# A change to a kernel

A Trainium2 kernel in raw Bass. Each change is traced through the code before it is run; then its result is given, and at the end why.

## The inputs

From the reference program:

~~~python
kernel_name = 'mk_seq_preln_d1_jaxref_r4_43890f'
_drawn_inputs = setup_inputs
def setup_inputs(seed: int=0):
    np.random.seed(seed)
    _w = jnp.asarray
    def _L0_attn_setup():
        import jax, jax.numpy as jnp
        import numpy as np
        HEADS = 32
        key = jax.random.key(seed)
        ks = jax.random.split(key, 5)
        H = 1024
        B, S = (2, 512)
        w_scale = 1.0 / np.sqrt(H)
        return {'x': jax.random.normal(ks[0], (B, S, H), dtype=jnp.float32), 'attn_qkvw': jax.random.normal(ks[1], (H, 3 * H), dtype=jnp.float32) * w_scale, 'attn_qkvb': jax.random.normal(ks[2], (3 * H,), dtype=jnp.float32) * 0.02, 'attn_ow': jax.random.normal(ks[3], (H, H), dtype=jnp.float32) * w_scale, 'attn_ob': jax.random.normal(ks[4], (H,), dtype=jnp.float32) * 0.02}
    _L0_attn_in = _L0_attn_setup()
    def _L0_ffn_setup():
        import jax, jax.numpy as jnp
        import numpy as np
        D = 1024
        F = 2752
        B, S = (4, 512)
        key = jax.random.key(seed)
        k_x, k_g, k_u, k_d = jax.random.split(key, 4)
        scale = 0.02
        return {'x': jax.random.normal(k_x, (B, S, D), dtype=jnp.float32), 'W_gate': jax.random.normal(k_g, (F, D), dtype=jnp.float32) * scale, 'W_up': jax.random.normal(k_u, (F, D), dtype=jnp.float32) * scale, 'W_down': jax.random.normal(k_d, (D, F), dtype=jnp.float32) * scale}
    _L0_ffn_in = _L0_ffn_setup()
    _d = {'L0_attn_x': _L0_attn_in['x'], 'L0_attn_attn_qkvw': _L0_attn_in['attn_qkvw'], 'L0_attn_attn_qkvb': _L0_attn_in['attn_qkvb'], 'L0_attn_attn_ow': _L0_attn_in['attn_ow'], 'L0_attn_attn_ob': _L0_attn_in['attn_ob'], 'L0_ffn_W_gate': _L0_ffn_in['W_gate'], 'L0_ffn_W_up': _L0_ffn_in['W_up'], 'L0_ffn_W_down': _L0_ffn_in['W_down']}
    _x0 = _d['L0_attn_x']
    _d['L0_attn_x'] = jax.random.normal(jax.random.fold_in(jax.random.key(seed), 1), (2, 1024, 1024), dtype=_x0.dtype)
    del _x0
    return _d
def setup_inputs(seed=0):
    import zlib
    import numpy as np
    out = dict(_drawn_inputs(seed))
    spreads = {}
    factors = {'L0_attn_attn_qkvb': 2.756, 'L0_attn_attn_ob': 2.815}
    for name, (base, spread) in spreads.items():
        noise = np.random.default_rng([zlib.crc32(name.encode()), seed]).standard_normal(out[name].shape)
        drawn = base * np.exp(spread * noise) if base else spread * noise
        out[name] = jnp.asarray(drawn.astype(out[name].dtype))
    for name, factor in factors.items():
        out[name] = (out[name] * factor).astype(out[name].dtype)
    return out
~~~

## The kernel

This version passes the check below. Parts that the changes do not touch are left out, as marked.

~~~python
import concourse.bass as bass
from concourse import mybir
from contextlib import ExitStack
B, S, H, HEADS, HD, F = 2, 1024, 1024, 32, 32, 2752
P = 128
KT = H // P
TT = S // P
NF = (F + P - 1) // P
FL = F - (NF - 1) * P
GH = 8
NG = HEADS // GH
ALL = B * HEADS
VW = 66
NPU = 5
LAG = 3
LEAD = 48
PACE = 3
AHEAD = 11
EPS = 1e-5
SCALE = HD ** -0.5
POOL_PL = (1, 4, 7, 10, 13)
NU = NF - 1
CH = NF // 2
AHEAD_G = 5
RING = 7
NW = 3 * NG
FIRST = [(0,), (1,), (2, 3), (4, 5), (6, 7)]
PLACE = [(0, 1, 2, 3, 4, 5, 6), (1, 2, 4, 0, 3, 6, 5)]
def schedule():
    steps, made, later, clock = [], {}, [], [0]
    def step(*s):
        steps.append(s)
        made[s] = clock[0]
    def defer(units, *s):
        later.append([units, s])
    follow = {}
    def due():
        clock[0] += 1
        for d in later:
            d[0] -= 1
        for d in [d for d in later if d[0] <= 0]:
            later.remove(d)
            step(*d[1])
            for units, s in follow.get(d[1][0], lambda *a: ())(*d[1][1:]):
                defer(units, *s)
    def until(*s):
        while s not in made:
            due()
# ... lines 49 to 65 left out
    def paired(n, i):
        for m in (2 * i, 2 * i + 1):
            for g in range(2):
                step("tr", n, m, g)
        step("e", n, i)
        step("bst", n, i)
    def transposed(n, t):
        for g in range(2):
            step("tr", n, t, g)
            step("trh", n, t, g)
            step("trl", n, t, g)
    def norm(i):
        step("norm", i)
        for t in FIRST[i]:
            if t + 4 < TT:
                step("xload", t + 4)
    loads = [0]
    def loaded(i):
        while loads[0] <= min(i, B * NW - 1):
            n = loads[0]
            if n:
                until("wlo", n - 1, 3)
            step("wload", n)
            for q in range(4):
                defer(5 + (4 if n > 2 else 1) * q, "whi", n, q)
            loads[0] += 1
    groups = []
    def bank(rest=1):
        while len(groups) >= 2 and clock[0] < made.get(groups[-2], clock[0]) + rest:
            yield None
    def past(g):
        while g >= 2 and ("ctx", GH * (g - 1) - 1, TT - 1, 1) not in made:
            yield None
    def v_group(g):
        loaded(3 * g + 1)
        until("wlo", 3 * g, 3)
        yield from past(g)
        for t in range(TT):
            yield from v_tile(g, t)
        loaded(3 * g + 2)
    def v_tile(g, t):
        yield from bank()
        for k in range(KT):
            step("v", g, t, k)
            if k == KT - 1:
                groups.append(("vl", g, t))
                defer(2, "vh", g, t)
            yield 1.5
# ... lines 114 to 146 left out
    def turned(t):
        while ("nready", 1, t) not in made:
            yield None
        for g in range(2):
            yield from bank(2)
            step("tr", 1, t, g)
            groups.append(("trl", 1, t, g))
            defer(1, "trh", 1, t, g)
            yield 2
        if t + 5 < TT:
            defer(2, "nload", 1, t + 5)
    def second_batch():
        defer(5, "nload", 1, 4)
        yield from turned(2)
        loaded(NW + 1)
        yield from past(NG)
        for t in range(TT):
            yield from v_tile(NG, t)
            if t + 3 < TT:
                yield from turned(t + 3)
        loaded(NW + 2)
        yield from qk_chunk(KT, 0)
        yield from qk_chunk(KT, 1)
    def project(b):
# ... lines 171 to 176 left out
        for t in range(TT):
# ... lines 178 to 196 left out
            if b == 1:
# ... lines 198 to 205 left out
                    if t < 4:
                        for m in (2 * t, 2 * t + 1):
                            defer(1, "nload", 2, m)
                elif t == 5:
                    for m in range(2):
                        step("bload", 0, m)
                    step("gin", 0)
                    step("gs", 0)
                    defer(6, "bsp", 0, 0)
                    defer(7, "bload", 0, 2)
                    defer(9, "gsp", 0, 0)
                    defer(11, "bsp", 0, 1)
                    defer(12, "bload", 0, 3)
                elif t == 6:
                    defer(1, "gsp", 0, 1)
                    defer(3, "bsp", 0, 2)
                    defer(4, "bload", 0, 4)
                    defer(6, "gsp", 0, 2)
                    defer(8, "gsp", 0, 3)
                    defer(9, "gin", 1)
    def background():
        for b in range(B):
            if b:
                yield from second_batch()
            for c in range(1, KT):
                if c % 2 == 0:
                    yield from v_group(NG * b + c // 2)
                yield from qk_chunk(KT * b + c, 0)
                yield from qk_chunk(KT * b + c, 1)
        yield from project(0)
    def run(steps_of):
        for _ in steps_of:
            due()
    def load_stack(j):
        if j < ALL:
            while ("qk", j // 4, 1, 1, KT - 1) not in made:
                more()
            for what in range(2):
                for half in range(2):
                    until("qkst", j // 4, what, half)
            step("stack", j)
    def scores(j, t, half):
        step("a", j, t, half)
        if t == TT - 1 and half == 1:
            step("mm", j)
            defer(2, "mrow", j)
# ... lines 252 to 276 left out
    for what in range(2):
# ... lines 278 to 281 left out
    def target(s):
        for (s0, w0), (s1, w1) in zip(marks, marks[1:]):
            if s <= s1:
                return w0 + (w1 - w0) * (s - s0) / (s1 - s0)
        return 1e9
    bg, spent = background(), 0
    def more():
        nonlocal spent
        w = next(bg)
        if w is None:
            due()
        else:
            spent += w
        return w
    def fill(s):
        nonlocal spent
        most = spent + 6
        while spent < min(target(s) + 4, most):
            w = next(bg, None)
            if w is None:
                break
            spent += w
# ... lines 304 to 314 left out
    def context(j, t, half):
        if t == 0 and half == 0:
            while ("v", j // GH, TT - 1, KT - 1) not in made:
                more()
            until("vl", j // GH, TT - 1)
        step("ctx", j, t, half)
        if t == TT - 1:
            step("u", j, half)
            if half == 1:
                defer(2, "ust", j)
                if j % 4 == 3:
                    sums.append(j // 4)
    def inverse(c):
        until("ust", 4 * c + 3)
        step("zin", c)
        defer(6 if c < B * KT - 1 else 4, "zinv", c)
# ... lines 331 to 378 left out
def products(u):
    return 3 if u % NF == NU else 7
def operands(u):
    return 2 if u % NF == NU else 7
def feed_forward(step):
# ... lines 384 to 386 left out
    follow = {}
    def then(u, q, *steps):
        follow.setdefault((u, q), []).extend(steps)
    for m in range(3, 7):
        then(0, m - 3, *[("bsp", 0, m)] + [("bload", 0, m + 2)] * (m < 5))
    then(1, 0, ("rstd", 3), ("nload", 3, 0), ("nload", 3, 1))
    for i in range(4):
        then(2 + 2 * i, 0, ("nnorm", 3, 2 * i), ("nnorm", 3, 2 * i + 1))
        then(2 + 2 * i, 3, ("pair", i))
        if i < 3:
            then(2 + 2 * i, 5, ("nload", 3, 2 * i + 2), ("nload", 3, 2 * i + 3))
    then(NU - 2, 0, ("bload", 1, 0), ("bload", 1, 1))
    for m, at_ in enumerate([(NU - 1, 4), (NU - 1, 5), (NU - 1, 6), (NU, 0), (NU, 1), (NF, 0), (NF, 1)]):
        then(*at_, *[("bsp", 1, m)] + [("bload", 1, m + 2)] * (m < 5))
    late = B * NF
    for m in range(2):
        then(late - 5, 2 * m, ("hin", m))
        then(late - 4, 2 * m, ("hsp", m))
    then(late - 3, 0, ("dload", 0), ("dload", 1))
    for f, at_ in enumerate([(late - 2, 2), (late - 2, 3), (late - 2, 4), (late - 2, 5), (late - 2, 6), (late - 1, 0),
                             (late - 1, 0), (late - 1, 1), (late - 1, 1), (late - 1, 1)]):
        then(*at_, ("dsp", f), ("dload", f + 2))
    early = 10
    ready = []
    for i, (u, q) in enumerate(order):
        want = needs[min(i + AHEAD_G, len(order) - 1)]
# ... lines 413 to 443 left out
    visits = B * TT
    for v in range(visits):
        if v == 0:
            for f in range(early, NF):
                step("dsp", f)
                if f + 2 < NF:
                    step("dload", f + 2)
                if f == 12:
                    step("hin", 2)
                if f == 15:
                    step("hsp", 2)
                    step("hin", 3)
            step("yin", 0)
        for c in range(2):
            step("y", v, c)
# ... lines 459 to 469 left out
def of_v(g, t):
    return g * TT + t + 1
def of_qk(c, what, half):
    return (c * 2 + what) * 2 + half + 1
def of_tile(j, t, half):
    return (j * TT + t) * 2 + half + 1
def of_split(i):
    return 4 * (i + 1)
def of_part(c, half):
    return 2 * c + half + 1
def of_tr(n, t, g):
    return (n * TT + t) * 2 + g + 1
def of_norm(n, t):
    return n * TT + t + 1
def of_rstd(n, i=0):
    return i + 1 if n == 0 else len(FIRST) + n
def of_o(n, half):
    return 2 * n + half + 1
def of_product(u, q):
    return u // NF * (7 * NU + 3) + u % NF * 7 + q + 1
def of_operand(u, q):
    return u // NF * (7 * NU + 2) + u % NF * 7 + q + 1
def of_sum(u, n):
    return u // NF * (7 * NU + 2) + u % NF * 7 + n + 1
def of_weights(u, n):
    return u // NF * 4 * NU + u % NF * 4 + n + 1
def of_hidden(u, half):
    return 2 * u + (half if u % NF < NU else 1 - half) + 1
def of_block(b, m):
    return 2 * (7 * b + m + 1)
def of_block_of(b, q):
    return of_block(b, PLACE[b].index(q))
def of_parts(m):
    return 4 * (m // 2) + (4 if m % 2 else 1)
def of_pair(n, i):
    return 4 * (4 * (n - 2) + i + 1)
def of_y(v, c):
    return 2 * v + c + 1
def on_pool(n):
    return n % 16 in POOL_PL and n // 16 < ALL - 1
def pool_lows(n):
    heads = min(n // 16, ALL - 1)
    return heads * len(POOL_PL) + (sum(m < n % 16 for m in POOL_PL) if heads < ALL - 1 else 0)
class Line:
    def __init__(self, engine, sems):
        self.engine, self.sems, self.passed = engine, sems, {}
    def wait_ge(self, name, n):
        if n > self.passed.get(name, 0):
            self.passed[name] = n
            self.engine.wait_ge(self.sems[name], n)
SEMS = ["d_const", "d_w", "g_wh", "v_wl", "p_tr", "a_xh", "v_xl", "v_st", "v_var", "a_sd", "v_rq", "v_n", "d_s", "v_ss",
        "p_v", "a_vh", "v_vl", "p_qk", "a_qh", "v_ql", "d_stg0", "d_stg1", "d_st0", "d_st1", "d_st2",
        "p_a", "v_mx", "v_mm", "p_m", "v_mh", "v_ml", "d_m0", "d_m1", "p_st", "a_p", "a_ph", "g_pl", "v_pl", "p_pv",
        "a_u", "d_u0", "d_u1", "d_z0", "d_z1", "v_r", "d_r0", "d_r1", "d_c0", "d_c1", "g_cs", "a_ch", "v_cl", "d_cs",
        "d_o0", "d_o1", "a_oh", "v_ol", "d_bo", "d_ct0", "d_ct1", "d_ct2", "d_xr0", "d_xr1", "d_xr2", "g_xr", "p_o", "v_o", "v_os",
        "d_ys0", "d_ys1", "d_ys2", "a_e", "v_e", "d_bs", "d_b0", "d_b1", "a_bh", "v_bl", "d_g0", "d_g1", "g_s", "a_gh", "v_gl",
        "p_g", "a_x", "v_po", "a_sl", "v_h", "d_hs0", "d_hs1", "d_d0", "d_d1", "a_dh", "v_dl", "d_h0", "d_h1", "a_hh", "v_hs", "v_hl",
        "p_y", "v_y", "d_yi0", "d_yi1", "d_out0", "d_out1", "v_one"] + [f"d_x{t}" for t in range(4)] + [f"d_n{t}" for t in range(TT)]
def program(nc, x, wqkv, bqkv, wo, bo, wgu, wt, wd, ident, out):
    f32, f32r = mybir.dt.float32, mybir.dt.float32r
    ALU, ACT, AX = mybir.AluOpType, mybir.ActivationFunctionType, mybir.AxisListType
    ctx = ExitStack()
    with ctx:
        s = {name: ctx.enter_context(nc.semaphore(name)) for name in SEMS}
        ps = [ctx.enter_context(nc.psum_tensor(f"ps{i}", [P, 512], f32)) for i in range(8)]
        def sb(name, shape, dt=f32):
            return ctx.enter_context(nc.sbuf_tensor(name, shape, dt))
# ... lines 537 to 549 left out
        def at(name, kb, shape, dt=f32, start=None):
            return nc.alloc_sbuf_tensor_at(name, shape, dt, offset=(zone if start is None else start) + int(1024 * kb))
# ... lines 552 to 576 left out
        eb = at("eb", 48, [P, 7, 4, P])
        bq = [(72, None), (88, None), (104, None)] + [(16 * i, base) for i in range(4)]
        bh = [at(f"bh{q}", kb, [P, 4, 512], f32r, start) for q, (kb, start) in enumerate(bq)]
        bl = [at(f"bl{q}", kb + 8, [P, 4, 512], f32r, start) for q, (kb, start) in enumerate(bq)]
        braw = [at(f"braw{i}", 120 + 8 * i, [P, 4, 512]) for i in range(2)]
        graw = [at(f"graw{i}", 16 + 8 * i, [P, 2, KT, P]) for i in range(2)]
        gh = [at(f"gh{i}", (32, 36, 40, 8, 12, 0, 4)[i], [P, 4, P], f32r) for i in range(RING)]
        gl = [at(f"gl{i}", (34, 38, 42, 10, 14, 2, 6)[i], [P, 4, P], f32r) for i in range(RING)]
        gs = [[at(f"gs{i}_{n}", (136, 141)[i] + 2 * n, [P, 4, P]) for n in range(2)] for i in range(2)]
        gx, gu, gy, gz = (at(f"g{n}", kb, [P, 512]) for n, kb in zip("xuyz", (44, 46, 149, 151)))
        hraw = [at(f"hraw{i}", 120 + 5.5 * i, [P, CH, P]) for i in range(2)]
        hh = [at(f"hh{i}", 48 + 11 * i, [P, CH, P], f32r) for i in range(2)]
        hl = [at(f"hl{i}", 53.5 + 11 * i, [P, CH, P], f32r) for i in range(2)]
        draw = [at("draw0", 145, [P, H]), at("draw1", 131, [P, H])]
        dq = [(88, None), (96, None), (104, None), (112, None), (16, base), (24, base), (72, None), (80, None), (0, base), (8, base),
              (48, base), (56, base), (32, base), (40, base), (0, None), (8, None), (16, None), (24, None), (32, None), (40, None), (136, None)]
        dh = [at(f"dh{f}", kb, [P, H], f32r, start) for f, (kb, start) in enumerate(dq)] + [at("dh21", 131, [P, H], f32r)]
        dl = [at(f"dl{f}", kb + 4, [P, H], f32r, start) for f, (kb, start) in enumerate(dq)] + [at("dl21", 149, [P, H], f32r)]
        yb = [at(f"yb{i}", (153, 70)[i], [P, 512]) for i in range(2)]
        def internal(name, shape):
            return nc.dram_tensor(name, shape, f32, kind="Internal").ap()
        q_d = internal("q_d", (2, B * H, S))
# ... lines 599 to 601 left out
        r_d = internal("r_d", (ALL, S))
        n_d = internal("n_d", (2, B * H, S))
        y_d = internal("y_d", (B, S, H))
        b_d = internal("b_d", (B, P, 7, 4, 512))
        h_d = internal("h_d", (B, F, S))
        plan = schedule()
        def halves(half):
            return slice(512 * half, 512 * half + 512)
        def tile_of(t):
            return slice(P * t, P * t + P)
        def tile_at(m):
            return 4 * (m % 2) + m // 2
        def tr_bank(n, t, g):
            return ps[4 * (n - 2) + 2 * (t % 2) + g]
        def last_use(u, q):
            return of_product(u, q if u % NF < NU else q + 1)
        split_order = [(u, q) for u in range(B * NF) for q in range(operands(u))]
        def ring_free(n):
            return last_use(*split_order[n - RING]) if n >= RING else 0
        def bank_read(n):
            b, r = divmod(n, 7 * NU + 3)
            u, q = b * NF + min(r // 7, NU), r - 7 * min(r // 7, NU)
            if q == 0:
                return "a_x", u + 1
            return "v_po", of_sum(u, q - 1 if q < 3 or u % NF == NU else q)
        def gu_operand(u, q):
            raw, (s0, s1) = graw[u % 2], gs[u % 2]
            if u % NF == NU:
                return raw[:, 0, 4 * q:4 * q + 4, :]
            return (raw[:, 0, 0:4, :], s1[:, :, :], raw[:, 1, 0:4, :], s0[:, :, :], raw[:, 1, 4:8, :], raw[:, 0, 4:8, :], s1[:, :, :])[q]
        def draw_of(f):
            return f % 2 if f < NF - 1 else 0
        def draws(f):
            return f // 2 + 1 if f < NF - 1 else NF // 2 + 2
        def block_free(b, q):
            return of_product(NF * b - 2, q) if q in (1, 2, 4) else of_product(NF * b - 1, {0: 0, 3: 1, 6: 1, 5: 2}[q])
        def down_free(f):
            q = (1, 1, 2, 2, 4, 4, 0, 0, 3, 3, 6, 6, 5, 5)[f] if f < 14 else None
            u = B * NF - 1
            return of_product(u, 2) if q is None else of_product(u - 1, q) if q in (1, 2, 4) else of_product(u, {0: 0, 3: 1, 6: 1, 5: 2}[q])
# ... lines 642 to 645 left out
            def product3(dst, ah, al, bh, bl, k, last):
                e.matmul(dst, ah, bh, start=(k == 0), stop=False)
                e.matmul(dst, al, bh, start=False, stop=False)
                return e.matmul(dst, ah, bl, start=False, stop=last)
# ... lines 650 to 791 left out
                    def down(f, half):
                        i, z = f % CH, halves(half)
                        h_, l_ = hh[f // CH][:, i, :], hl[f // CH][:, i, :]
                        pe.wait_ge("v_hl", 2 * v + f // CH + 1)
                        pe.wait_ge("v_dl", f + 1)
                        e.matmul(banks[half][:, :], h_, dh[f][:, z], start=(f == 0), stop=False)
                        if f < NF - 1:
                            e.matmul(banks[half][:, :], l_, dh[f][:, z], start=False, stop=False)
                        return e.matmul(banks[half][:, :], h_, dl[f][:, z], start=False, stop=(f == NF - 1))
# ... lines 801 to 808 left out
        def act_program(e):
            act = Line(e, s)
            for what, *at_ in plan:
# ... lines 812 to 834 left out
                        act.wait_ge("p_pv", of_tile(GH * (g - 1) - 1, TT - 1, 1))
# ... lines 836 to 861 left out
                    act.wait_ge("p_pv", of_tile(j, TT - 1, half))
# ... lines 863 to 871 left out
                elif what == "ohi":
# ... lines 873 to 876 left out
                    act.wait_ge("p_v", of_v(B * NG - 1, TT - 1))
                    e.activation(xh[:, k, z], oraw[i % 2][:, k, :], ACT.Copy).then_inc(s["a_oh"], 1)
                elif what == "e":
                    n, i = at_
                    act.wait_ge("d_bs", 16 * (4 * (n - 2) + i))
                    for q, m, g in ((0, 0, 0), (5, 0, 1), (2, 1, 0), (6, 1, 1)):
                        act.wait_ge("p_tr", of_tr(n, 2 * i + m, g))
                        src = tr_bank(n, m, g)[:, :].rearrange("p (k c) -> p k c", k=4)
                        e.activation(eb[:, q, :, :], src, ACT.Copy).then_inc(s["a_e"], 1)
                elif what == "bsp":
                    b, m = at_
                    q, n = PLACE[b][m], 7 * b + m
                    act.wait_ge(f"d_b{n % 2}", 16 * (n // 2 + 1))
                    if b:
                        act.wait_ge("p_g", block_free(b, q))
                    elif q >= 3:
                        act.wait_ge("p_o", of_o(B * TT - 1, 1))
                    for i in range(2):
                        z = slice(2 * i, 2 * i + 2)
                        e.activation(bh[q][:, z, :], braw[n % 2][:, z, :], ACT.Copy).then_inc(s["a_bh"], 1)
                elif what == "gsp":
                    u, q = at_
                    n = of_operand(u, q) - 1
                    act.wait_ge(f"d_g{u % 2}", 16 * (u // 2 + 1))
                    if u % NF < NU and q in (1, 2, 3, 6):
                        act.wait_ge("g_s", of_weights(u, {1: 2, 2: 1, 3: 0, 6: 3}[q]))
                    act.wait_ge("p_g", ring_free(n))
                    if n < RING:
                        act.wait_ge("p_o", of_o(B * TT - (3, 1)[n > 4], 1))
# ... lines 906 to 915 left out
                elif what == "silu":
                    u, half = at_
                    if u % NF < NU:
                        src = (gx, gu)[half]
                        act.wait_ge("v_po", of_sum(u, 5 + half))
                        e.activation(src[:, :], src[:, :], ACT.Silu).then_inc(s["a_sl"], 1)
                    else:
                        act.wait_ge("v_po", of_sum(u, 1 - half))
                        act.wait_ge(f"d_hs{half}", 16 * u)
                        e.activation((gy, gz)[half][P - FL:P, :], (gx, gu)[half][0:P - FL, :], ACT.Silu).then_inc(s["a_sl"], 1)
                elif what == "dsp":
                    f, = at_
                    act.wait_ge(f"d_d{draw_of(f)}", 16 * draws(f))
                    act.wait_ge("p_g", down_free(f))
                    if f >= 14:
                        act.wait_ge("v_h", of_hidden(B * NF - 1, 1))
                    if f == NF - 1:
                        act.wait_ge("v_dl", NF - 2)
                    e.activation(dh[f][:, :], draw[draw_of(f)][:, :], ACT.Copy).then_inc(s["a_dh"], 1)
                elif what == "hsp":
                    m, = at_
                    c = m % 2
                    act.wait_ge(f"d_h{c}", 16 * (m // 2 + 1) * (1 + 2 * c))
                    act.wait_ge("p_y", m - 1)
                    if c == 0:
                        e.activation(hh[c][:, :, :], hraw[c][:, :, :], ACT.Copy).then_inc(s["a_hh"], 1)
                    else:
                        i = CH - 1
# ... lines 944 to 946 left out
        def dve_program(e):
# ... lines 948 to 964 left out
            for what, *at_ in plan:
# ... lines 966 to 1082 left out
                elif what == "osum":
                    n, half = at_
                    z = halves(half)
                    dve.wait_ge("p_o", of_o(n, half))
                    dve.wait_ge("g_xr", n + 1)
                    e.tensor_tensor(xr[n % 3][:, z], ps[6 + bank_of["o", n, half]][:, :], xr[n % 3][:, z], ALU.add).then_inc(s["v_o"], 1)
                elif what == "e":
                    n, i = at_
                    first = of_pair(n, i) - 4
                    b12, b21, b22 = (tr_bank(n, m, g)[:, :].rearrange("p (k c) -> p k c", k=4) for m, g in ((1, 0), (0, 1), (1, 1)))
                    dve.wait_ge("d_bs", 16 * (4 * (n - 2) + i))
                    dve.wait_ge("p_tr", of_tr(n, 2 * i + 1, 1))
                    dve.wait_ge("a_e", first + 3)
                    e.tensor_tensor(eb[:, 3, :, :], b12, eb[:, 0, :, :], ALU.subtract).then_inc(s["v_e"], 1)
                    dve.wait_ge("a_e", first + 4)
                    e.tensor_tensor(eb[:, 2, :, :], b22, eb[:, 2, :, :], ALU.subtract).then_inc(s["v_e"], 1)
                    dve.wait_ge("v_e", first + 1)
                    e.tensor_tensor(eb[:, 1, :, :], b22, eb[:, 3, :, :], ALU.subtract).then_inc(s["v_e"], 1)
                    dve.wait_ge("v_e", first + 3)
                    e.scalar_tensor_tensor(eb[:, 4, :, :], b21, -1.0, eb[:, 1, :, :], ALU.mult, ALU.add).then_inc(s["v_e"], 1)
                elif what == "bsp":
                    b, m = at_
                    q, n = PLACE[b][m], 7 * b + m
                    for i in range(2):
                        z = slice(2 * i, 2 * i + 2)
                        dve.wait_ge("a_bh", of_block(b, m) - 1 + i)
                        e.tensor_tensor(bl[q][:, z, :], braw[n % 2][:, z, :], bh[q][:, z, :], ALU.subtract).then_inc(s["v_bl"], 1)
                elif what == "gsp":
                    u, q = at_
                    n = of_operand(u, q) - 1
                    dve.wait_ge("a_gh", n + 1)
                    e.tensor_tensor(gl[n % RING][:, :, :], gu_operand(u, q), gh[n % RING][:, :, :], ALU.subtract).then_inc(s["v_gl"], 1)
                elif what == "g":
                    u, q = at_
# ... lines 1117 to 1126 left out
                        e.tensor_tensor(to[:, :], bk[:, :], gx[:, :], ALU.add).then_inc(s["v_po"], 1)
# ... lines 1128 to 1130 left out
                        e.tensor_tensor(gu[:, :], bk[:, :], gx[:, :], ALU.add).then_inc(s["v_po"], 1)
# ... lines 1132 to 1137 left out
                        e.tensor_tensor(gy[:, :], bk[:, :], gu[:, :], ALU.add).then_inc(s["v_po"], 1)
# ... lines 1139 to 1141 left out
                        e.tensor_tensor(gz[:, :], bk[:, :], gy[:, :], ALU.add).then_inc(s["v_po"], 1)
                        e.tensor_tensor(gu[:, :], bk[:, :], gu[:, :], ALU.add).then_inc(s["v_po"], 1)
                    elif q == 4:
                        dve.wait_ge("v_po", of_sum(u, 2))
                        e.scalar_tensor_tensor(gy[:, :], bk[:, :], -1.0, gy[:, :], ALU.mult, ALU.add).then_inc(s["v_po"], 1)
                    elif q == 5:
                        e.tensor_tensor(gx[:, :], bk[:, :], gx[:, :], ALU.add).then_inc(s["v_po"], 1)
                    else:
                        dve.wait_ge("v_po", of_sum(u, 3))
                        e.tensor_tensor(gu[:, :], bk[:, :], gu[:, :], ALU.add).then_inc(s["v_po"], 1)
                elif what == "mul":
                    u, half = at_
                    w = slice(0 if u % NF < NU else P - FL, P)
                    gate, up = (gx, gu)[half], (gy, gz)[half]
                    dve.wait_ge("a_sl", of_hidden(u, half))
                    if u % NF < NU:
                        dve.wait_ge("v_po", of_sum(u, 4 if half == 0 else 2))
                    e.tensor_tensor(up[w, :], up[w, :], gate[w, :], ALU.mult).then_inc(s["v_h"], 1)
                elif what == "dsp":
                    f, = at_
                    dve.wait_ge("a_dh", f + 1)
                    if f == NF - 1:
                        for i in range(2):
                            dve.wait_ge(f"d_hs{i}", 16 * B * NF)
                    e.tensor_tensor(dl[f][:, :], draw[draw_of(f)][:, :], dh[f][:, :], ALU.subtract).then_inc(s["v_dl"], 1)
                elif what == "hsp":
                    m, = at_
                    c = m % 2
                    dve.wait_ge("p_y", m - 1)
                    if c == 0:
                        dve.wait_ge("a_hh", of_parts(m))
                        e.tensor_tensor(hl[c][:, :, :], hraw[c][:, :, :], hh[c][:, :, :], ALU.subtract).then_inc(s["v_hl"], 1)
                    else:
                        i = CH - 1
                        dve.wait_ge("a_hh", of_parts(m))
                        e.tensor_tensor(hh[c][FL:P, i, :], hraw[c][FL:P, i, :], hl[c][FL:P, i, :], ALU.subtract).then_inc(s["v_hs"], 1)
                        e.tensor_tensor(hl[c][:, 0:i, :], hraw[c][:, 0:i, :], hh[c][:, 0:i, :], ALU.subtract).then_inc(s["v_hl"], 1)
# ... lines 1179 to 1184 left out
                        e.tensor_tensor(yb[half][:, :], bk[:, :], yb[half][:, :], ALU.add).then_inc(s["v_y"], 1)
# ... lines 1186 to 1238 left out
        def sp_program(e):
            sp = Line(e, s)
            def copy(dst, src, name):
                dst, src = (a.bitcast(f32) if a.dtype == f32r else a for a in (dst, src))
                e.dma_start(dst, src).then_inc(s[name], 16)
            for what, *at_ in plan:
# ... lines 1245 to 1255 left out
                elif what == "nload":
# ... lines 1257 to 1263 left out
                    else:
# ... lines 1265 to 1268 left out
                        else:
                            sp.wait_ge("d_cs", 32 * of_part(B * KT - 1, 1))
                            sp.wait_ge("p_st", of_tile(ALL - 1, TT - 1, 1))
                            sp.wait_ge("p_a", of_tile(ALL - 1, TT - 1, 1))
                        r = tile_at(t) + TT * (n - 2)
                        if n == 2:
                            sp.wait_ge(f"d_ys{r % 3}", 16 * (r // 3 + 1))
                        else:
# ... lines 1277 to 1329 left out
                        sp.wait_ge("p_pv", of_tile(ALL - 1, TT - 1, 1))
# ... lines 1331 to 1380 left out
                elif what == "ystore":
                    n, = at_
                    b, t = divmod(n, TT)
                    sp.wait_ge("v_o", of_o(n, 1))
                    copy(y_d[b, tile_of(t), :], xr[n % 3][:, :], f"d_ys{n % 3}")
                elif what == "bst":
                    n, i = at_
                    sp.wait_ge("a_e", of_pair(n, i))
                    sp.wait_ge("v_e", of_pair(n, i))
                    copy(b_d[n - 2, :, :, :, tile_of(i)], eb[:, :, :, :], "d_bs")
                elif what == "bload":
                    b, m = at_
                    n = 7 * b + m
                    sp.wait_ge("d_bs", 16 * 4 * (b + 1))
                    if n >= 2:
                        sp.wait_ge("v_bl", of_block(0, n - 2))
                    elif n == 0:
                        sp.wait_ge("p_pv", of_tile(ALL - 1, TT - 1, 1))
                        for i in range(2):
                            sp.wait_ge(f"d_u{i}", 48 * ALL // 2)
                            sp.wait_ge(f"d_m{i}", 32 * ALL // 2)
                        sp.wait_ge("d_cs", 32 * of_part(B * KT - 1, 1))
                    copy(braw[n % 2][:, :, :], b_d[b, :, PLACE[b][m], :, :], f"d_b{n % 2}")
                elif what == "gin":
                    u, = at_
                    if u >= 2:
                        sp.wait_ge("v_gl", of_operand(u - 2, operands(u - 2) - 1))
                    elif u:
                        sp.wait_ge("p_o", of_o(B * TT - 2, 1))
                    else:
                        sp.wait_ge("v_ol", 16)
# ... lines 1412 to 1415 left out
                elif what == "hst":
                    u, half = at_
                    b, f = divmod(u, NF)
                    sp.wait_ge("v_h", of_hidden(u, half))
                    w = slice(0 if f < NU else P - FL, P)
                    copy(h_d[b, P * f:P * f + (P if f < NU else FL), halves(half)], (gy, gz)[half][w, :], f"d_hs{half}")
                elif what == "dload":
                    f, = at_
                    if f >= 2:
                        sp.wait_ge("v_dl", f - 1 if f < NF - 1 else f)
                    elif f:
                        sp.wait_ge("v_bl", of_block(1, 6))
                    if f < NF - 1:
                        copy(draw[draw_of(f)][:, :], wd[P * f:P * f + P, :], f"d_d{draw_of(f)}")
                    else:
                        copy(draw[draw_of(f)][0:FL, :], wd[P * f:P * f + FL, :], f"d_d{draw_of(f)}")
                        copy(draw[draw_of(f)][FL:P, :], wd[P * f:P * f + FL, :], f"d_d{draw_of(f)}")
                elif what == "hin":
                    m, = at_
                    v, c = divmod(m, 2)
                    b, q = v // TT, tile_of(v % TT)
                    for i in range(2):
                        sp.wait_ge(f"d_hs{i}", 16 * NF * (b + 1))
                    if m >= 2:
                        sp.wait_ge("v_hl", m - 1)
# ... lines 1441 to 1464 left out
        for step in plan:
# ... lines 1466 to 1481 left out
def kernel(L0_attn_x, L0_attn_attn_qkvw, L0_attn_attn_qkvb, L0_attn_attn_ow, L0_attn_attn_ob,
# ... lines 1483 to 1489 left out
    def rows_first(w):
        return c(w.reshape(-1, P, KT, P).transpose(0, 3, 2, 1))
# ... lines 1492 to 1503 left out
    args = [nc.dram_tensor(f"in_{n}", a.shape, mybir.dt.from_np(a.dtype), kind="ExternalInput").ap() for n, a in arrays.items()]
    args.append(nc.dram_tensor("out_0", (B, S, H), mybir.dt.float32, kind="ExternalOutput").ap())
# ... lines 1506 to 1509 left out
~~~

## The check

Each version is built for the chip and then run in the instruction-level simulator with its race detector on. The run must end, and the outputs must be finite and agree with the reference within bounds. A version can fail by a data race, a semaphore race, a deadlock, NaN or inf, wrong values, a read of memory that it has not written, or a refusal by the build. The simulator fills memory that was never written with NaN and refuses most reads of bytes that still belong to an earlier tile.

## Change 1, to the kernel above

~~~diff
--- before.py
+++ after.py
@@ -68,7 +68,6 @@
             for g in range(2):
                 step("tr", n, m, g)
         step("e", n, i)
-        step("bst", n, i)
     def transposed(n, t):
         for g in range(2):
             step("tr", n, t, g)
@@ -206,20 +205,18 @@
                     if t < 4:
                         for m in (2 * t, 2 * t + 1):
                             defer(1, "nload", 2, m)
+                    else:
+                        step("gin", 0)
                 elif t == 5:
+                    defer(5, "gs", 0)
                     for m in range(2):
-                        step("bload", 0, m)
-                    step("gin", 0)
-                    step("gs", 0)
-                    defer(6, "bsp", 0, 0)
-                    defer(7, "bload", 0, 2)
-                    defer(9, "gsp", 0, 0)
-                    defer(11, "bsp", 0, 1)
-                    defer(12, "bload", 0, 3)
+                        defer(2 + 6 * m, "bhi", 0, m)
+                        defer(4 + 6 * m, "blo", 0, m)
+                    defer(6, "gsp", 0, 0)
+                    defer(11, "gsp", 0, 1)
                 elif t == 6:
-                    defer(1, "gsp", 0, 1)
-                    defer(3, "bsp", 0, 2)
-                    defer(4, "bload", 0, 4)
+                    defer(2, "bhi", 0, 2)
+                    defer(4, "blo", 0, 2)
                     defer(6, "gsp", 0, 2)
                     defer(8, "gsp", 0, 3)
                     defer(9, "gin", 1)
@@ -388,7 +385,7 @@
     def then(u, q, *steps):
         follow.setdefault((u, q), []).extend(steps)
     for m in range(3, 7):
-        then(0, m - 3, *[("bsp", 0, m)] + [("bload", 0, m + 2)] * (m < 5))
+        then(0, m - 3, ("bhi", 0, m), ("blo", 0, m))
     then(1, 0, ("rstd", 3), ("nload", 3, 0), ("nload", 3, 1))
     for i in range(4):
         then(2 + 2 * i, 0, ("nnorm", 3, 2 * i), ("nnorm", 3, 2 * i + 1))
@@ -396,17 +393,19 @@
         if i < 3:
             then(2 + 2 * i, 5, ("nload", 3, 2 * i + 2), ("nload", 3, 2 * i + 3))
     then(NU - 2, 0, ("bload", 1, 0), ("bload", 1, 1))
-    for m, at_ in enumerate([(NU - 1, 4), (NU - 1, 5), (NU - 1, 6), (NU, 0), (NU, 1), (NF, 0), (NF, 1)]):
-        then(*at_, *[("bsp", 1, m)] + [("bload", 1, m + 2)] * (m < 5))
+    for m, hi, lo in ((0, (NU - 1, 2), (NU - 1, 3)), (1, (NU - 1, 3), (NU - 1, 4)), (2, (NU - 1, 5), (NU - 1, 6)), (3, (NU, 0), (NU, 0)),
+                      (4, (NU, 1), (NU, 1)), (5, (NU, 2), (NF, 0)), (6, (NF, 0), (NF, 1))):
+        then(*hi, ("bhi", 1, m))
+        then(*lo, *[("blo", 1, m)] + [("bload", 1, m + 2)] * (m < 5))
     late = B * NF
     for m in range(2):
         then(late - 5, 2 * m, ("hin", m))
         then(late - 4, 2 * m, ("hsp", m))
-    then(late - 3, 0, ("dload", 0), ("dload", 1))
-    for f, at_ in enumerate([(late - 2, 2), (late - 2, 3), (late - 2, 4), (late - 2, 5), (late - 2, 6), (late - 1, 0),
-                             (late - 1, 0), (late - 1, 1), (late - 1, 1), (late - 1, 1)]):
-        then(*at_, ("dsp", f), ("dload", f + 2))
-    early = 10
+    for f, at_ in enumerate([(late - 2, 1)] * 2 + [(late - 2, 2)] * 2 + [(late - 2, 4)] * 2 + [(late - 1, 0)] * 2 + [(late - 1, 1)] * 4):
+        then(*at_, ("dload", f))
+    for f, at_ in enumerate([(late - 2, 3), (late - 2, 4), (late - 2, 5), (late - 2, 6), (late - 1, 0), (late - 1, 0)]):
+        then(*at_, ("dsp", f))
+    loaded, early = 12, 6
     ready = []
     for i, (u, q) in enumerate(order):
         want = needs[min(i + AHEAD_G, len(order) - 1)]
@@ -444,15 +443,14 @@
     visits = B * TT
     for v in range(visits):
         if v == 0:
+            for f in range(loaded, NF):
+                step("dload", f)
+            for m in (2, 3):
+                step("hin", m)
             for f in range(early, NF):
                 step("dsp", f)
-                if f + 2 < NF:
-                    step("dload", f + 2)
-                if f == 12:
-                    step("hin", 2)
-                if f == 15:
+                if f == 16:
                     step("hsp", 2)
-                    step("hin", 3)
             step("yin", 0)
         for c in range(2):
             step("y", v, c)
@@ -523,7 +521,7 @@
         "a_u", "d_u0", "d_u1", "d_z0", "d_z1", "v_r", "d_r0", "d_r1", "d_c0", "d_c1", "g_cs", "a_ch", "v_cl", "d_cs",
         "d_o0", "d_o1", "a_oh", "v_ol", "d_bo", "d_ct0", "d_ct1", "d_ct2", "d_xr0", "d_xr1", "d_xr2", "g_xr", "p_o", "v_o", "v_os",
         "d_ys0", "d_ys1", "d_ys2", "a_e", "v_e", "d_bs", "d_b0", "d_b1", "a_bh", "v_bl", "d_g0", "d_g1", "g_s", "a_gh", "v_gl",
-        "p_g", "a_x", "v_po", "a_sl", "v_h", "d_hs0", "d_hs1", "d_d0", "d_d1", "a_dh", "v_dl", "d_h0", "d_h1", "a_hh", "v_hs", "v_hl",
+        "p_g", "a_x", "v_po", "a_sl", "v_h", "d_hs0", "d_hs1", "d_d0", "d_d1", "d_d2", "d_d3", "a_dh", "v_dl", "d_h0", "d_h1", "a_hh", "v_hs", "v_hl",
         "p_y", "v_y", "d_yi0", "d_yi1", "d_out0", "d_out1", "v_one"] + [f"d_x{t}" for t in range(4)] + [f"d_n{t}" for t in range(TT)]
 def program(nc, x, wqkv, bqkv, wo, bo, wgu, wt, wd, ident, out):
     f32, f32r = mybir.dt.float32, mybir.dt.float32r
@@ -579,6 +577,7 @@
         bh = [at(f"bh{q}", kb, [P, 4, 512], f32r, start) for q, (kb, start) in enumerate(bq)]
         bl = [at(f"bl{q}", kb + 8, [P, 4, 512], f32r, start) for q, (kb, start) in enumerate(bq)]
         braw = [at(f"braw{i}", 120 + 8 * i, [P, 4, 512]) for i in range(2)]
+        whole = [at(f"whole{q}", kb, [P, 4, 512]) for q, kb in enumerate((80, 96, 112, 120, 128, 48, 56))]
         graw = [at(f"graw{i}", 16 + 8 * i, [P, 2, KT, P]) for i in range(2)]
         gh = [at(f"gh{i}", (32, 36, 40, 8, 12, 0, 4)[i], [P, 4, P], f32r) for i in range(RING)]
         gl = [at(f"gl{i}", (34, 38, 42, 10, 14, 2, 6)[i], [P, 4, P], f32r) for i in range(RING)]
@@ -587,11 +586,11 @@
         hraw = [at(f"hraw{i}", 120 + 5.5 * i, [P, CH, P]) for i in range(2)]
         hh = [at(f"hh{i}", 48 + 11 * i, [P, CH, P], f32r) for i in range(2)]
         hl = [at(f"hl{i}", 53.5 + 11 * i, [P, CH, P], f32r) for i in range(2)]
-        draw = [at("draw0", 145, [P, H]), at("draw1", 131, [P, H])]
         dq = [(88, None), (96, None), (104, None), (112, None), (16, base), (24, base), (72, None), (80, None), (0, base), (8, base),
               (48, base), (56, base), (32, base), (40, base), (0, None), (8, None), (16, None), (24, None), (32, None), (40, None), (136, None)]
         dh = [at(f"dh{f}", kb, [P, H], f32r, start) for f, (kb, start) in enumerate(dq)] + [at("dh21", 131, [P, H], f32r)]
         dl = [at(f"dl{f}", kb + 4, [P, H], f32r, start) for f, (kb, start) in enumerate(dq)] + [at("dl21", 149, [P, H], f32r)]
+        draw = [at(f"draw{f}", kb + 4, [P, H], f32, start) for f, (kb, start) in enumerate(dq)] + [at("draw21", 149, [P, H])]
         yb = [at(f"yb{i}", (153, 70)[i], [P, 512]) for i in range(2)]
         def internal(name, shape):
             return nc.dram_tensor(name, shape, f32, kind="Internal").ap()
@@ -602,7 +601,7 @@
         r_d = internal("r_d", (ALL, S))
         n_d = internal("n_d", (2, B * H, S))
         y_d = internal("y_d", (B, S, H))
-        b_d = internal("b_d", (B, P, 7, 4, 512))
+        b_d = internal("b_d", (P, 7, 4, 512))
         h_d = internal("h_d", (B, F, S))
         plan = schedule()
         def halves(half):
@@ -629,10 +628,10 @@
             if u % NF == NU:
                 return raw[:, 0, 4 * q:4 * q + 4, :]
             return (raw[:, 0, 0:4, :], s1[:, :, :], raw[:, 1, 0:4, :], s0[:, :, :], raw[:, 1, 4:8, :], raw[:, 0, 4:8, :], s1[:, :, :])[q]
-        def draw_of(f):
-            return f % 2 if f < NF - 1 else 0
-        def draws(f):
-            return f // 2 + 1 if f < NF - 1 else NF // 2 + 2
+        def block_raw(b, m):
+            return whole[PLACE[0][m]] if b == 0 else braw[m % 2]
+        def parts_of(n, i):
+            return [eb[:, q, :, :] if n == 3 else whole[q][:, :, tile_of(i)] for q in range(7)]
         def block_free(b, q):
             return of_product(NF * b - 2, q) if q in (1, 2, 4) else of_product(NF * b - 1, {0: 0, 3: 1, 6: 1, 5: 2}[q])
         def down_free(f):
@@ -878,22 +877,26 @@
                     e.activation(xh[:, k, z], oraw[i % 2][:, k, :], ACT.Copy).then_inc(s["a_oh"], 1)
                 elif what == "e":
                     n, i = at_
-                    act.wait_ge("d_bs", 16 * (4 * (n - 2) + i))
+                    part = parts_of(n, i)
+                    if n == 3:
+                        act.wait_ge("v_bl", of_block(0, 6))
+                        act.wait_ge("d_bs", 16 * i)
                     for q, m, g in ((0, 0, 0), (5, 0, 1), (2, 1, 0), (6, 1, 1)):
                         act.wait_ge("p_tr", of_tr(n, 2 * i + m, g))
                         src = tr_bank(n, m, g)[:, :].rearrange("p (k c) -> p k c", k=4)
-                        e.activation(eb[:, q, :, :], src, ACT.Copy).then_inc(s["a_e"], 1)
-                elif what == "bsp":
+                        e.activation(part[q], src, ACT.Copy).then_inc(s["a_e"], 1)
+                elif what == "bhi":
                     b, m = at_
-                    q, n = PLACE[b][m], 7 * b + m
-                    act.wait_ge(f"d_b{n % 2}", 16 * (n // 2 + 1))
+                    q = PLACE[b][m]
                     if b:
+                        act.wait_ge(f"d_b{m % 2}", 16 * (m // 2 + 1))
                         act.wait_ge("p_g", block_free(b, q))
-                    elif q >= 3:
-                        act.wait_ge("p_o", of_o(B * TT - 1, 1))
+                    else:
+                        act.wait_ge("v_e", of_pair(2, 3))
+                        act.wait_ge("p_o", of_o(B * TT - 1, 1) if q >= 3 else 0)
                     for i in range(2):
                         z = slice(2 * i, 2 * i + 2)
-                        e.activation(bh[q][:, z, :], braw[n % 2][:, z, :], ACT.Copy).then_inc(s["a_bh"], 1)
+                        e.activation(bh[q][:, z, :], block_raw(b, m)[:, z, :], ACT.Copy).then_inc(s["a_bh"], 1)
                 elif what == "gsp":
                     u, q = at_
                     n = of_operand(u, q) - 1
@@ -925,13 +928,10 @@
                         e.activation((gy, gz)[half][P - FL:P, :], (gx, gu)[half][0:P - FL, :], ACT.Silu).then_inc(s["a_sl"], 1)
                 elif what == "dsp":
                     f, = at_
-                    act.wait_ge(f"d_d{draw_of(f)}", 16 * draws(f))
-                    act.wait_ge("p_g", down_free(f))
-                    if f >= 14:
-                        act.wait_ge("v_h", of_hidden(B * NF - 1, 1))
+                    act.wait_ge(f"d_d{f % 4}", 16 * (f // 4 + 1 + (f == NF - 1)))
                     if f == NF - 1:
-                        act.wait_ge("v_dl", NF - 2)
-                    e.activation(dh[f][:, :], draw[draw_of(f)][:, :], ACT.Copy).then_inc(s["a_dh"], 1)
+                        act.wait_ge("v_bl", of_block(1, 6))
+                    e.activation(dh[f][:, :], draw[f][:, :], ACT.Copy).then_inc(s["a_dh"], 1)
                 elif what == "hsp":
                     m, = at_
                     c = m % 2
@@ -1090,23 +1090,24 @@
                     n, i = at_
                     first = of_pair(n, i) - 4
                     b12, b21, b22 = (tr_bank(n, m, g)[:, :].rearrange("p (k c) -> p k c", k=4) for m, g in ((1, 0), (0, 1), (1, 1)))
-                    dve.wait_ge("d_bs", 16 * (4 * (n - 2) + i))
+                    part = parts_of(n, i)
+                    dve.wait_ge("d_bs", 16 * i if n == 3 else 0)
                     dve.wait_ge("p_tr", of_tr(n, 2 * i + 1, 1))
                     dve.wait_ge("a_e", first + 3)
-                    e.tensor_tensor(eb[:, 3, :, :], b12, eb[:, 0, :, :], ALU.subtract).then_inc(s["v_e"], 1)
+                    e.tensor_tensor(part[3], b12, part[0], ALU.subtract).then_inc(s["v_e"], 1)
                     dve.wait_ge("a_e", first + 4)
-                    e.tensor_tensor(eb[:, 2, :, :], b22, eb[:, 2, :, :], ALU.subtract).then_inc(s["v_e"], 1)
+                    e.tensor_tensor(part[2], b22, part[2], ALU.subtract).then_inc(s["v_e"], 1)
                     dve.wait_ge("v_e", first + 1)
-                    e.tensor_tensor(eb[:, 1, :, :], b22, eb[:, 3, :, :], ALU.subtract).then_inc(s["v_e"], 1)
+                    e.tensor_tensor(part[1], b22, part[3], ALU.subtract).then_inc(s["v_e"], 1)
                     dve.wait_ge("v_e", first + 3)
-                    e.scalar_tensor_tensor(eb[:, 4, :, :], b21, -1.0, eb[:, 1, :, :], ALU.mult, ALU.add).then_inc(s["v_e"], 1)
-                elif what == "bsp":
+                    e.scalar_tensor_tensor(part[4], b21, -1.0, part[1], ALU.mult, ALU.add).then_inc(s["v_e"], 1)
+                elif what == "blo":
                     b, m = at_
-                    q, n = PLACE[b][m], 7 * b + m
+                    q = PLACE[b][m]
                     for i in range(2):
                         z = slice(2 * i, 2 * i + 2)
                         dve.wait_ge("a_bh", of_block(b, m) - 1 + i)
-                        e.tensor_tensor(bl[q][:, z, :], braw[n % 2][:, z, :], bh[q][:, z, :], ALU.subtract).then_inc(s["v_bl"], 1)
+                        e.tensor_tensor(bl[q][:, z, :], block_raw(b, m)[:, z, :], bh[q][:, z, :], ALU.subtract).then_inc(s["v_bl"], 1)
                 elif what == "gsp":
                     u, q = at_
                     n = of_operand(u, q) - 1
@@ -1160,10 +1161,7 @@
                 elif what == "dsp":
                     f, = at_
                     dve.wait_ge("a_dh", f + 1)
-                    if f == NF - 1:
-                        for i in range(2):
-                            dve.wait_ge(f"d_hs{i}", 16 * B * NF)
-                    e.tensor_tensor(dl[f][:, :], draw[draw_of(f)][:, :], dh[f][:, :], ALU.subtract).then_inc(s["v_dl"], 1)
+                    e.tensor_tensor(dl[f][:, :], draw[f][:, :], dh[f][:, :], ALU.subtract).then_inc(s["v_dl"], 1)
                 elif what == "hsp":
                     m, = at_
                     c = m % 2
@@ -1270,6 +1268,10 @@
                             sp.wait_ge("d_cs", 32 * of_part(B * KT - 1, 1))
                             sp.wait_ge("p_st", of_tile(ALL - 1, TT - 1, 1))
                             sp.wait_ge("p_a", of_tile(ALL - 1, TT - 1, 1))
+                            sp.wait_ge("p_pv", of_tile(ALL - 1, TT - 1, 1))
+                            for i in range(2):
+                                sp.wait_ge(f"d_u{i}", 48 * ALL // 2)
+                                sp.wait_ge(f"d_m{i}", 32 * ALL // 2)
                         r = tile_at(t) + TT * (n - 2)
                         if n == 2:
                             sp.wait_ge(f"d_ys{r % 3}", 16 * (r // 3 + 1))
@@ -1387,20 +1389,12 @@
                     n, i = at_
                     sp.wait_ge("a_e", of_pair(n, i))
                     sp.wait_ge("v_e", of_pair(n, i))
-                    copy(b_d[n - 2, :, :, :, tile_of(i)], eb[:, :, :, :], "d_bs")
+                    copy(b_d[:, :, :, tile_of(i)], eb[:, :, :, :], "d_bs")
                 elif what == "bload":
                     b, m = at_
-                    n = 7 * b + m
-                    sp.wait_ge("d_bs", 16 * 4 * (b + 1))
-                    if n >= 2:
-                        sp.wait_ge("v_bl", of_block(0, n - 2))
-                    elif n == 0:
-                        sp.wait_ge("p_pv", of_tile(ALL - 1, TT - 1, 1))
-                        for i in range(2):
-                            sp.wait_ge(f"d_u{i}", 48 * ALL // 2)
-                            sp.wait_ge(f"d_m{i}", 32 * ALL // 2)
-                        sp.wait_ge("d_cs", 32 * of_part(B * KT - 1, 1))
-                    copy(braw[n % 2][:, :, :], b_d[b, :, PLACE[b][m], :, :], f"d_b{n % 2}")
+                    sp.wait_ge("d_bs", 16 * 4)
+                    sp.wait_ge("v_bl", of_block(1, m - 2) if m >= 2 else of_block(0, 6))
+                    copy(braw[m % 2][:, :, :], b_d[:, PLACE[b][m], :, :], f"d_b{m % 2}")
                 elif what == "gin":
                     u, = at_
                     if u >= 2:
@@ -1421,15 +1415,15 @@
                     copy(h_d[b, P * f:P * f + (P if f < NU else FL), halves(half)], (gy, gz)[half][w, :], f"d_hs{half}")
                 elif what == "dload":
                     f, = at_
-                    if f >= 2:
-                        sp.wait_ge("v_dl", f - 1 if f < NF - 1 else f)
-                    elif f:
-                        sp.wait_ge("v_bl", of_block(1, 6))
+                    sp.wait_ge("p_g", down_free(f))
+                    if f >= 14:
+                        sp.wait_ge("v_h", of_hidden(B * NF - 1, 0))
                     if f < NF - 1:
-                        copy(draw[draw_of(f)][:, :], wd[P * f:P * f + P, :], f"d_d{draw_of(f)}")
-                    else:
-                        copy(draw[draw_of(f)][0:FL, :], wd[P * f:P * f + FL, :], f"d_d{draw_of(f)}")
-                        copy(draw[draw_of(f)][FL:P, :], wd[P * f:P * f + FL, :], f"d_d{draw_of(f)}")
+                        copy(draw[f][:, :], wd[P * f:P * f + P, :], f"d_d{f % 4}")
+                    else:
+                        for i in range(2):
+                            sp.wait_ge(f"d_hs{i}", 16 * B * NF)
+                            copy(draw[f][FL * i:FL * i + FL, :], wd[P * f:P * f + FL, :], f"d_d{f % 4}")
                 elif what == "hin":
                     m, = at_
                     v, c = divmod(m, 2)
~~~

### Trace

1. The hunks, in order:
- `paired`: drops `bst` for n=2.
- `project`: `gin 0` moves to the `else` of `t < 4`. `bsp`/`bload` of batch 0 become `bhi`/`blo` with new defers.
- `feed_forward`: `bsp` is split for both batches. Loads `dload` 0..11 are placed by a list, `dsp` 0..5 by another; `loaded, early = 12, 6`.
- Visit 0: all remaining `dload`, then `hin` 2 and 3, then `dsp` 6..21.
- `SEMS`: adds `d_d2`, `d_d3`.
- Buffers: seven `whole` tiles of 8 KiB; `draw` becomes 22 tiles at the addresses of `dl`; `b_d` loses its batch axis.
- Helpers: `draw_of`/`draws` replaced by `block_raw`, `parts_of`.
- ACT and DVE: `e`, `bhi`/`blo`, `dsp` get new operands and waits.
- SP: `nload` gains p_pv, d_u and d_m waits; `bst`, `bload` and `dload` change.

2. Batch 0 combinations. `part[q]` is `whole[q][:, :, tile_of(i)]`, 4 x 128 per partition, the same shape as the old `eb[:, q]`. Pairs i=0..3 fill all 512 columns. Who writes each q? ACT writes 0, 5, 2, 6; DVE writes 3, 2, 1, 4. All seven are written before `bhi`, which waits `v_e >= of_pair(2, 3)` = 16. DVE passed `a_e >= first + 4` before its second increment, so v_e = 16 also covers ACT's own writes. Closed.

3. Does `blo` overwrite what it still needs? whole0, 1, 2 sit at 80, 96, 112, exactly `bl[0..2]` (72+8, 88+8, 104+8). The subtraction reads and writes the same elements at the same positions, and `a_bh` orders the ACT read first. whole3 and whole4 sit at 120 and 128, apart from `bl[3]` and `bl[4]` in `base`. In-place aliasing closes.

4. Are the `whole` bytes free when `e` first writes them? The removed `bload` block waited for p_pv, both d_u, both d_m and d_cs. The first three are added in `nload`, beside the existing d_cs, p_st and p_a waits. The intended chain is SP nload, norm, PE transpose, `p_tr`, ACT. Old `eb` covered 48 to 62 KiB, and whole6 covers 56 to 64, so 62 to 64 is new at this time. The allocations at lines 552 to 576 are left out; that small overlap stays undecided.

5. Batch 1 blocks. `eb` reuses 48 to 62 after `act.wait_ge("v_bl", of_block(0, 6))` = 14, the end of reads of whole5 and whole6. Later pairs wait `d_bs >= 16 * i`, matching a count that now starts at batch 1. `bload(1,0)` and `(1,1)` wait for `v_bl` 14, which frees whole3 and whole4; `bload(1,2)` waits `of_block(1,0)` = 16. `d_b0` goes 16, 32, 48, 64 for m = 0, 2, 4, 6, each load following the consumption of the earlier one. Closed. The expansion of `pair` for n=3, with its `bst`, lies in left-out lines.

6. Address lifetimes of the new `draw`. draw0 is at zone 92, inside old `bh[1]`; `down_free(0)` is product (late-2, 1). draw6 at 76 is inside `bh[0]` and waits product (late-1, 0). draw19 at 44 covers gx and gu; `of_hidden(B*NF-1, 0)` = 2u+2 is the last of the two halves in that unit, so the silu and mul reads are over. draw21 at 149 covers gy and gz. FL = 2752 - 2688 = 64. Does the first half copy, after only d_hs0, strike gz while it is being stored? It writes rows 0 to 63, whereas the last stores read rows 64 to 127. The second copy waits for d_hs1 as well. Closed. dh21 at 131 lies on old `braw1`, and ACT waits `v_bl` of block (1,6). Closed.

7. Order of the early loads and deadlock. `dload(0)` is deferred behind product (late-2, 1), which is the product it waits for; loads 2, 4, 6 and 8 likewise match their units. The exact emission order of the follow lists is left out. Nothing printed shows a wait cycle.

8. Completion counts of `d_d`. The load line is `copy(draw[f]..., f"d_d{f % 4}")`, adding 16. The consumer is `act.wait_ge(f"d_d{f % 4}", 16 * (f // 4 + 1 + (f == NF - 1)))`. For f = 0 the wait is d_d0 >= 16; for f = 4, 32; for f = 14, d_d2 >= 64; for f = 18, d_d2 >= 80; for f = 21, d_d1 >= 16*7 = 112 (six loads, the last in two copies, 7 increments). The totals agree.

9. Can a later load meet an earlier wait? In the old code `dload(f)` waited `v_dl >= f - 1`, so load f-2 on the same semaphore had been consumed before load f was issued. That wait is removed. At visit 0 SP now issues 12 to 21 in a row. `dload(14)` and `dload(18)` both wait `p_g` for product (u, 2) and `v_h` = 2u+2; after the first passes, `Line` emits nothing for the second. No wait on d_d2, a_dh or v_dl stands between them. Both are in flight on d_d2.

10. Does the shared SP queue order them? The Trainium skill's DMA page says completion is not FIFO per issuing engine: a load is split over up to 16 engines, each posting its own +1, and two in-flight DMAs on one semaphore can satisfy the first one's count early. draw14 and draw18 have 128 partitions, so all 16 engines are used. With d_d2 at 48, some +1s of load 18 can stand in for missing ones of load 14, and `d_d2 >= 64` passes with part of draw14 not landed. ACT then copies it into dh14.

11. Does some other wait close it? ACT `dsp` waits only on d_d, plus v_bl for f = 21; DVE waits on a_dh. `dload` no longer looks at any consumer. Loads 12, 16, 20 on d_d0; 13, 17, 21 on d_d1; and 15, 19 on d_d3 have the same shape. Loads 0 and 4 may overlap too, being gated only by PE products.

12. The remaining `hin` change: `hin(2)` waits v_hl >= 1 and `hin(3)` waits v_hl >= 2, so those hidden tiles are freed and their semaphores serialised. Closed.

13. Weighing: the batch-0 rewrite holds together where printed, with 62 to 64 KiB and the follow order unseen. The fault shown by printed lines is the removal of consumption gating while `d_d0..d_d3` are shared by several outstanding loads, so one wait can be met by different increments. This exists on every schedule at visit 0. The forecast is a semaphore race reported on the `d_d` waits, the main doubt being whether the detector takes loads on one queue as ordered.

Verdict before the run: it fails with a semaphore race (chance of passing: 30 in 100).

### Result

The version failed with a semaphore race.

~~~text
SemaphoreRace: SP (I-34989) increments semaphore 190:d_d0 from 16 to 32 and is not ordered after Activation (I-24433)'s wait for it >= 16, which can be met by SP (I-34983) (incremented it to 16) and also by this update: on hardware the wait may pass after either.
~~~

## Trying a fix

Steps 9 to 11 found this fault: with `dload` no longer waiting on `v_dl`, the increment of `d_d0` from 16 to 32 may replace part of the load counted by Activation's wait for 16. Each `dload` has to follow completion of its predecessor on that semaphore.

~~~diff
--- before.py
+++ after.py
@@ -1417,4 +1417,5 @@
                     f, = at_
                     sp.wait_ge("p_g", down_free(f))
+                    sp.wait_ge(f"d_d{f % 4}", 16 * (f // 4))
                     if f >= 14:
                         sp.wait_ge("v_h", of_hidden(B * NF - 1, 0))
~~~

Load f is now issued only after the f // 4 earlier loads of its semaphore have landed, so its increments are ordered after those the earlier wait counted. Four loads may still be in flight, without gating by consumers. The two copies of load 21 are counted together at 112, after 80. SP waits only on loads already issued, so no cycle arises. The main risk is a hidden memory race in the new `whole` or `draw` lifetimes, notably 62 to 64 KiB. Chance of passing: 77 in 100.

The patched version passed the check.

The run confirms that this wait removes the reported race; the patched version was not run on a chip. It cures the fault: a load adds to its semaphore only after the earlier loads there have landed. It gives up having more than four loads in flight, and a blocked SP also holds back its later steps. That SP waits only on loads already issued rests, for the early ones, on the left-out follow order.

## Why change 1 failed

For a wait for at least a count, an increment that it did not count is safe when ordered after the wait or after the increments that it counted; this is how the simulator's race detector judges it. Before the change, `sp.wait_ge("v_dl", f - 1 if f < NF - 1 else f)` gave the first order. The patch gives the second. On a chip the unpatched loads could let ACT read stale bytes of a `draw` tile.

The trace in hindsight. Steps 9 and 10 decided it: the consumption wait was gone while the semaphores were shared. They centred on loads 14 and 18; step 11 named 0 and 4 as a possible pair. The message is about that pair: of the `dsp` steps only `dsp(0)` waits for 16 on `d_d0`, and load 4 is the second load there, the one that takes it from 16 to 32.

Step 6 holds in "the last of the two halves in that unit": `of_hidden(B*NF-1, 0)` is 2u+2 because the last unit uses `1 - half`. `v_h` counts `mul` results and not stores, and for the stores the step rests on the `d_hs` waits and the rows.

Step 4 rested on left-out allocations, and step 7 on left-out follow order. The patched version keeps those lines, so the simulator did not object to them; that says nothing of a chip.

To carry over. When a change issues DMA loads further ahead, check for each shared semaphore that the next load on it, if the wait for the previous one does not count it, is ordered after that wait, or after the previous load's full count. If the consumer wait that gave this order is removed, order the next load after the consumer's wait in another way, wait for the previous load's completion before issuing the next, or give each load in flight its own semaphore, as the Trainium skill's DMA page advises.
